# A change to a kernel

A Trainium2 kernel in Tile. Each change is traced through the code before it is run; then its result is given, and at the end why.

## The inputs

From the reference program:

~~~python
kernel_name = 'mk_pixart_seq_d1_seqx_r2_67aa4b'
~~~

The reference program's inputs, by name, type and shape:

~~~text
x: float32 [16, 1024, 512]
ctx_1024: float32 [16, 64, 512]
cond_1024: float32 [16, 512]
L0_xcond_Wq: float32 [512, 512]
L0_xcond_bq: float32 [512]
L0_xcond_Wkv: float32 [512, 1024]
L0_xcond_bkv: float32 [1024]
L0_xcond_Wp: float32 [512, 512]
L0_xcond_bp: float32 [512]
L0_xcond_Wss_q: float32 [512, 1024]
L0_xcond_bss_q: float32 [1024]
L0_xcond_Wss_kv: float32 [512, 1024]
L0_xcond_bss_kv: float32 [1024]
~~~

## The kernel

This version passes the check below.

~~~python
import math
from contextlib import ExitStack
import concourse.bass as bass
import concourse.tile as tile
from concourse import mybir
from concourse._compat import with_exitstack
from concourse.masks import make_identity
F32 = mybir.dt.float32
AF = mybir.ActivationFunctionType
ALU = mybir.AluOpType
AX = mybir.AxisListType
PSUM = bass.MemoryType.PSUM
P = 128
EPS = 1e-5
@with_exitstack
def cross_attention_block(
    ctx: ExitStack,
    tc: tile.TileContext,
    x: bass.AP,
    context: bass.AP,
    cond: bass.AP,
    w_q: bass.AP,
    b_q: bass.AP,
    w_kv: bass.AP,
    b_kv: bass.AP,
    w_p: bass.AP,
    b_p: bass.AP,
    w_ss_q: bass.AP,
    b_ss_q: bass.AP,
    w_ss_kv: bass.AP,
    b_ss_kv: bass.AP,
    out: bass.AP,
):
    nc = tc.nc
    B, LQ, H = x.shape
    LKV = context.shape[1]
    NH = 16
    DH = H // NH
    NC = H // P
    HPC = P // DH
    TB = 512
    NT = TB // P
    BPB = LQ // TB
    NB = B * BPB
    NJ = TB // 32
    HK = LKV // 2
    SCALE = 1.0 / math.sqrt(DH)
    assert H == 512 and 2 * LKV == P and BPB == 2 and NC == 4 and HPC == 4 and B == 16
    const = ctx.enter_context(tc.tile_pool(name="const", bufs=1))
    xpool = ctx.enter_context(tc.tile_pool(name="xpool", bufs=2))
    hpool = ctx.enter_context(tc.tile_pool(name="hpool", bufs=1))
    qpool = ctx.enter_context(tc.tile_pool(name="qpool", bufs=2))
    big = ctx.enter_context(tc.tile_pool(name="big", bufs=1))
    rpool = ctx.enter_context(tc.tile_pool(name="rpool", bufs=1))
    opool = ctx.enter_context(tc.tile_pool(name="opool", bufs=1))
    kvpool = ctx.enter_context(tc.tile_pool(name="kvpool", bufs=1))
    dram = ctx.enter_context(tc.tile_pool(name="dram", bufs=2, space=bass.MemoryType.DRAM))
    small = ctx.enter_context(tc.tile_pool(name="small", bufs=3))
    ps_s = ctx.enter_context(tc.tile_pool(name="ps_s", bufs=2, space=PSUM))
    ps_m = ctx.enter_context(tc.tile_pool(name="ps_m", bufs=1, space=PSUM))
    ctx.enter_context(tc.manual_schedule())
    nc.scalar.preload_act_table_set("natural_log_exp_and_others")
    ring = [0, 1, 2, 3]
    def bank(name, k=None):
        if k is None:
            k = ring.pop(0)
            ring.append(k)
        return ps_m.tile([P, TB], F32, tag=f"mm{k}", name=name)
    early = opool.tile([P, NC, TB], F32, tag="ot", name="early").rearrange("p c n -> p (c n)")
    room = [0]
    def early_tile(p, n):
        room[0] += n
        return early[:p, room[0] - n : room[0]]
    c_sb = early_tile(B, H)
    nc.sync.dma_start(c_sb, cond)
    ctx_tiles, x_tiles, r_tiles = {}, {}, {}
    def load_context(b):
        t = kvpool.tile([P, H], F32, tag="ctx", name=f"ctx_{b}")
        nc.sync.dma_start(t, context[b : b + 2].rearrange("b k h -> (b k) h"))
        ctx_tiles[b] = t
    def rows_of(a, i):
        b, s = divmod(i, BPB)
        return a[b, s * TB : (s + 1) * TB, :].rearrange("(t p) h -> p t h", p=P)
    def load_x(i):
        t = xpool.tile([P, NT, H], F32, tag="x", name=f"x_{i}")
        nc.sync.dma_start(t, rows_of(x, i))
        x_tiles[i] = t
    def load_residual(i):
        tag = "r" if i < NB - 1 else "x"
        r = xpool.tile([P, NT, H], F32, tag=tag, name=f"r_{i}")
        nc.sync.dma_start(r, rows_of(x, i))
        r_tiles[i] = r
    w_ss = {}
    def load_scale_shift(name, w):
        for j in range(2):
            t = big.tile([P, NC, H], F32, tag=f"big{len(w_ss)}", name=f"wss_{name}_{j}")
            nc.sync.dma_start(t, w[:, j * H : (j + 1) * H].rearrange("(c p) o -> p c o", p=P))
            w_ss[name, j] = t
    load_x(0)
    NBR = 6 * NC
    brow = early_tile(NBR, P)
    at = 0
    for src, n in ((b_ss_q, 2 * NC), (b_ss_kv, 2 * NC), (b_q, NC), (b_kv[0:H], NC)):
        nc.sync.dma_start(brow[at : at + n, :], src.rearrange("(r f) -> r f", f=P))
        at += n
    load_scale_shift("q", w_ss_q)
    w_q_sb = const.tile([P, NC, H], F32, name="w_q_sb")
    nc.sync.dma_start(w_q_sb, w_q.rearrange("(c p) o -> p c o", p=P))
    load_context(0)
    load_x(1)
    load_scale_shift("kv", w_ss_kv)
    w_kv_sb = const.tile([P, NC, 2 * H], F32, name="w_kv_sb")
    nc.sync.dma_start(w_kv_sb, w_kv.rearrange("(c p) o -> p c o", p=P))
    b_v_sb = const.tile([P, P], F32, name="b_v_sb")
    for c in range(NC):
        nc.sync.dma_start(
            b_v_sb[c * 32 : (c + 1) * 32, :],
            b_kv[H + c * P : H + (c + 1) * P].rearrange("(o h) -> o h", o=1).to_broadcast([32, P]),
        )
    b_p_sb = const.tile([P, H], F32, name="b_p_sb")
    w_p_sb = const.tile([P, NC, H], F32, name="w_p_sb")
    def load_projection_bias():
        nc.sync.dma_start(b_p_sb, b_p.rearrange("(o h) -> o h", o=1).to_broadcast([P, H]))
    def load_projection():
        nc.sync.dma_start(w_p_sb, w_p.rearrange("(c p) o -> p c o", p=P))
    ident = const.tile([P, P], F32, name="ident")
    make_identity(nc, ident)
    eps_sb = const.tile([P, 1], F32, name="eps_sb")
    nc.vector.memset(eps_sb, EPS)
    ln_half = const.tile([P, 1], F32, name="ln_half")
    nc.vector.memset(ln_half, -math.log(2.0))
    BW = 32
    silu_t = early_tile(P, NC * BW).rearrange("p (c b) -> p c b", c=NC)
    nc.vector.memset(silu_t, 0.0)
    pc = bank("pc")
    for c in range(NC):
        nc.tensor.transpose(
            pc[:, c * B : (c + 1) * B], c_sb[:, c * P : (c + 1) * P], ident[:B, :B]
        )
    pcv = pc[:, : NC * B].rearrange("p (c b) -> p c b", c=NC)
    den = early_tile(P, NC * B).rearrange("p (c b) -> p c b", c=NC)
    nc.scalar.activation(den, pcv, AF.Exp, scale=-1.0)
    nc.vector.tensor_scalar_add(den, den, 1.0)
    nc.vector.reciprocal(den, den)
    nc.vector.tensor_tensor(silu_t[:, :, :B], pcv, den, ALU.mult)
    bias_t = const.tile([P, NBR], F32, name="bias_t")
    bq_t = bias_t[:, 4 * NC : 5 * NC]
    bk_t = bias_t[:, 5 * NC : 6 * NC]
    def biases():
        pb = bank("pb")
        nc.tensor.transpose(pb[:, :NBR], brow, ident[:NBR, :NBR])
        nc.vector.tensor_copy(bias_t, pb[:, :NBR])
    ss, ssr = {}, {}
    def scale_shift_rows(name, h):
        pss = bank(f"pss_{name}_{h}")
        for c in range(NC):
            for p in range(NC):
                nc.tensor.matmul(
                    pss[32 * p : 32 * p + 32, :P],
                    lhsT=silu_t[:, c, :],
                    rhs=w_ss[name, h][:, c, p * P : (p + 1) * P],
                    start=(c == 0),
                    stop=(c == NC - 1),
                )
        ssr[name, h] = early_tile(P, P)
        nc.vector.tensor_copy(ssr[name, h], pss[:, :P])
    def scale_shift(name, off, h):
        pst = bank(f"pst_{name}_{h}")
        nc.tensor.transpose(pst[:, :P], ssr.pop((name, h)), ident)
        if h == 0:
            ss[name] = const.tile([P, 2 * NC, BW], F32, name=f"ss_{name}")
        at = h * NC
        t = ss[name][:, at : at + NC, :]
        nc.vector.tensor_tensor(
            t,
            pst[:, :P].rearrange("f (p b) -> f p b", p=NC),
            bias_t[:, off + at : off + at + NC].unsqueeze(2).to_broadcast([P, NC, BW]),
            ALU.add,
        )
        if h == 0:
            nc.vector.tensor_scalar_add(t, t, 1.0)
    def row_stats(mv, r):
        bs = small.tile([P, 6], F32, tag="bs", name="bs")
        nc.vector.bn_stats(bs, r)
        nc.vector.bn_aggr(mv, bs)
    def rstd_of(mv, n, tag, apart):
        most = NT + 1 if tag == "q" else 1
        rstd = small.tile([P, 2, most], F32, tag=f"rstd{tag}", name=f"rstd{tag}")
        work = small.tile([P, 4, most], F32, tag=f"work{tag}", name=f"work{tag}")
        whole, rstd, work = rstd, rstd[:, :, :n], work[:, :, :n]
        half, w, ve, minus = (work[:, k, :] for k in range(4))
        mean, var = mv[:, :, 0], mv[:, :, 1]
        nc.scalar.activation(half, var, AF.Ln, bias=eps_sb)
        nc.scalar.activation(half, half, AF.Exp, scale=-0.5, bias=ln_half)
        if apart:
            nc.scalar.activation(w, half, AF.Square, scale=2.0)
            nc.scalar.activation(ve, var, AF.Identity, bias=eps_sb)
            nc.scalar.mul(minus, mean, -1.0)
            nc.gpsimd.tensor_tensor(w, ve, w, ALU.mult)
            nc.gpsimd.tensor_scalar(w, w, -1.0, 3.0, ALU.mult, ALU.add)
            nc.gpsimd.tensor_tensor(rstd[:, 0, :], w, half, ALU.mult)
            nc.gpsimd.tensor_tensor(rstd[:, 1, :], rstd[:, 0, :], minus, ALU.mult)
        else:
            tt = nc.vector.scalar_tensor_tensor
            tt(w, half, -4.0, half, ALU.mult, ALU.mult)
            tt(w, var, EPS, w, ALU.add, ALU.mult)
            tt(rstd[:, 0, :], w, 3.0, half, ALU.add, ALU.mult)
            tt(rstd[:, 1, :], rstd[:, 0, :], -1.0, mean, ALU.mult, ALU.mult)
        return whole
    q_mv, q_rstd, kv_rstd = {}, {}, {}
    def q_stats(i, ts=range(NT), kvb=None):
        if ts[0] == 0:
            q_mv[i] = small.tile([P, NT + 1, 2], F32, tag="mvq", name=f"mvq_{i}")
        for t in ts:
            row_stats(q_mv[i][:, t, :], x_tiles[i][:, t, :])
        if kvb is not None:
            row_stats(q_mv[i][:, NT, :], ctx_tiles[kvb])
    def q_scale(i, kvb=None):
        n = NT if kvb is None else NT + 1
        q_rstd[i] = rstd_of(q_mv.pop(i)[:, :n, :], n, "q", i > 1)
        if kvb is not None:
            kv_rstd[kvb] = (q_rstd[i], NT)
    kv_mv = {}
    def kv_stats(b):
        kv_mv[b] = small.tile([P, 1, 2], F32, tag="mvk", name=f"mvk_{b}")
        row_stats(kv_mv[b][:, 0, :], ctx_tiles[b])
    def kv_scale(b):
        kv_rstd[b] = (rstd_of(kv_mv.pop(b), 1, "k", b > 0), 0)
    def normalise(dst, src, rstd, j):
        nc.scalar.activation(
            dst, src, AF.Identity, bias=rstd[:, 1, j : j + 1], scale=rstd[:, 0, j : j + 1]
        )
    def hidden(i, ts):
        for t in ts:
            normalise(x_tiles[i][:, t, :], x_tiles[i][:, t, :], q_rstd[i], t)
    def residual(i, ts=range(NT)):
        for t in ts:
            nc.gpsimd.tensor_add(r_tiles[i][:, t, :], r_tiles[i][:, t, :], b_p_sb)
    k_tiles, v_tiles, xk_tiles, hk_tiles = {}, {}, {}, {}
    def context_hidden(b):
        hk = kvpool.tile([P, H], F32, tag="hk", name=f"hk_{b}")
        normalise(hk, ctx_tiles.pop(b), *kv_rstd.pop(b))
        hk_tiles[b] = hk
    def spare(name):
        return ps_s.tile([P, 2, TB], F32, tag="s", name=name)[:, 0, :]
    def context_turned(b, pt):
        hk = hk_tiles.pop(b)
        for c in range(NC):
            nc.tensor.transpose(pt[:, c * P : (c + 1) * P], hk[:, c * P : (c + 1) * P], ident)
        xk_tiles[b] = kvpool.tile([P, NC, P], F32, tag="xk", name=f"xk_{b}")
    pkt_tiles = {}
    def context_scaled(b):
        pkt_tiles[b] = spare(f"pkt_{b}")
        context_turned(b, pkt_tiles[b])
    def by_batch(t):
        return t.rearrange("p c (j k) -> p c j k", j=2)
    def of_batches(b, at):
        t = ss["kv"][:, at : at + NC, b : b + 2]
        return t.unsqueeze(3).to_broadcast([P, NC, 2, LKV])
    def context_scale(b):
        pt = pkt_tiles.pop(b).rearrange("p (c k) -> p c k", c=NC)
        nc.vector.tensor_tensor(by_batch(xk_tiles[b]), by_batch(pt), of_batches(b, 0), ALU.mult)
    def context_shift(b):
        xk = by_batch(xk_tiles[b])
        nc.gpsimd.tensor_tensor(xk, xk, of_batches(b, NC), ALU.add)
    def context_features(b):
        pt = bank(f"pkt_{b}")
        context_turned(b, pt)
        xk = xk_tiles[b]
        sk = ss["kv"]
        for c in range(NC):
            for j in range(2):
                at = c * P + j * LKV
                nc.scalar.activation(
                    xk[:, c, j * LKV : (j + 1) * LKV],
                    pt[:, at : at + LKV],
                    AF.Identity,
                    scale=sk[:, c, b + j : b + j + 1],
                    bias=sk[:, NC + c, b + j : b + j + 1],
                )
    pk_tiles = {}
    def key_products(b, pk):
        xk = xk_tiles[b]
        pk_tiles[b] = pk
        for o in range(NC):
            for c in range(NC):
                nc.tensor.matmul(
                    pk[:, o * P : (o + 1) * P],
                    lhsT=w_kv_sb[:, c, o * P : (o + 1) * P],
                    rhs=xk[:, c, :],
                    start=(c == 0),
                    stop=(c == NC - 1),
                )
    def key_tiles(b):
        pk = pk_tiles.pop(b)
        kt = kvpool.tile([P, NC, P], F32, tag="kt", name=f"kt_{b}", bufs=2)
        nc.vector.tensor_tensor(
            kt,
            pk.rearrange("p (c k) -> p c k", c=NC),
            bk_t.unsqueeze(2).to_broadcast([P, NC, P]),
            ALU.add,
        )
        for j in range(2):
            k_tiles[b + j] = kt[:, :, j * LKV : (j + 1) * LKV]
    pv_tiles = {}
    def keys(b):
        key_products(b, bank(f"pk_{b}"))
        key_tiles(b)
    def value_products(b, pv=None):
        xk = xk_tiles.pop(b)
        pv = bank(f"pv_{b}") if pv is None else pv
        pv = pv.rearrange("p (j z f) -> p j z f", j=2, z=2)
        for j in range(2):
            for z in range(2):
                at = j * LKV + z * HK
                for k in range(NC):
                    for c in range(NC):
                        nc.tensor.matmul(
                            pv[c * 32 : (c + 1) * 32, j, z, :],
                            lhsT=xk[:, k, at : at + HK],
                            rhs=w_kv_sb[:, k, H + c * P : H + (c + 1) * P],
                            start=(k == 0),
                            stop=(k == NC - 1),
                        )
        pv_tiles[b] = pv
    def value_tiles(b):
        pv = pv_tiles.pop(b)
        for j in range(2):
            vt = kvpool.tile([P, 2, P], F32, tag="vt", name=f"vt_{b + j}", bufs=4)
            nc.vector.tensor_tensor(
                vt, pv[:, j], b_v_sb.unsqueeze(1).to_broadcast([P, 2, P]), ALU.add
            )
            v_tiles[b + j] = vt
    xt_tiles, qt_tiles, wq_tiles, ht_tiles = {}, {}, {}, {}
    bqs = const.tile([P, NC, BW], F32, name="bqs")
    bqs_rows = early_tile(P, P)
    def query_bias_rows():
        pbq = bank("pbq")
        for c in range(NC):
            for o in range(NC):
                nc.tensor.matmul(
                    pbq[32 * o : 32 * o + 32, :P],
                    lhsT=ss["q"][:, NC + c, :],
                    rhs=w_q_sb[:, c, o * P : (o + 1) * P],
                    start=(c == 0),
                    stop=(c == NC - 1),
                )
        nc.vector.tensor_copy(bqs_rows, pbq[:, :P])
    def query_bias():
        pbt = bank("pbt")
        nc.tensor.transpose(pbt[:, :P], bqs_rows, ident)
        nc.vector.tensor_tensor(
            bqs,
            pbt[:, :P].rearrange("p (o b) -> p o b", o=NC),
            bq_t.unsqueeze(2).to_broadcast([P, NC, BW]),
            ALU.add,
        )
    def query_weights(b):
        t = qpool.tile([P, NC, H], F32, tag="wq", name=f"wq_{b}")
        for c in range(NC):
            scale = ss["q"][:, c, b : b + 1]
            if b == 0 and c % 2:
                nc.vector.tensor_scalar_mul(t[:, c, :], w_q_sb[:, c, :], scale)
            else:
                nc.scalar.mul(t[:, c, :], w_q_sb[:, c, :], scale)
        wq_tiles[b] = t
    def turn(i, ts):
        if ts[0] == 0:
            ht_tiles[i] = hpool.tile([P, 4, NC, NT, 32], F32, tag="ht", name=f"ht_{i}")
        for t in ts:
            nc.vector.transpose(
                ht_tiles[i][:, :, :, t, :].rearrange("p k c b -> p c k b"),
                x_tiles[i][:, t, :].rearrange("p (c k b) -> p c k b", c=NC, k=4),
            )
        if ts[-1] == NT - 1:
            x_tiles.pop(i)
    def move(i):
        ht = ht_tiles.pop(i)
        xt = qpool.tile([P, 4, NC, NT * 32], F32, tag="xt", name=f"xt_{i}")
        for k in range(4):
            for g in range(4):
                (nc.scalar if i == 1 and k > 1 else nc.sync).dma_start(
                    xt[32 * k : 32 * k + 32, g],
                    ht[32 * g : 32 * g + 32, k].rearrange("p c t b -> p c (t b)"),
                )
        xt_tiles[i] = xt
    def first_features(ts):
        if 0 in ts:
            xt_tiles[0] = qpool.tile([P, 4, NC, P], F32, tag="xt", name="xt_0")
        for t in ts:
            pt = bank(f"pxt_{t}")
            for c in range(NC):
                nc.tensor.transpose(
                    pt[:, c * P : (c + 1) * P], x_tiles[0][:, t, c * P : (c + 1) * P], ident
                )
            dst = xt_tiles[0][:, t].rearrange("p c n -> p (c n)")
            if t % 2:
                nc.vector.tensor_copy(dst, pt)
            else:
                nc.scalar.copy(dst, pt)
        if ts[-1] == NT - 1:
            x_tiles.pop(0)
    pq_tiles = {}
    def queries(i, o, later=False):
        xt, b = xt_tiles[i], i // BPB
        w = wq_tiles.get(b, w_q_sb)
        if o == 0:
            tag = "vb" if i in (1, 3) else "qt"
            qt_tiles[i] = qpool.tile([P, NC, TB], F32, tag=tag, name=f"qt_{i}", bufs=1)
        pq = bank(f"pq_{i}_{o}")
        for c in range(NC):
            nc.tensor.matmul(
                pq.rearrange("p (g n) -> p g n", g=4),
                lhsT=w[:, c, o * P : (o + 1) * P],
                rhs=xt[:, :, c, :],
                start=(c == 0),
                stop=(c == NC - 1),
            )
        pq_tiles[i, o] = pq
        if not later:
            queried(i, o)
    def queried(i, o):
        pq, b = pq_tiles.pop((i, o)), i // BPB
        dst = qt_tiles[i][:, o, :]
        if i > 0:
            dst = dst.rearrange("p (t g b) -> p g t b", t=NT, g=4)
            pq = pq.rearrange("p (g t b) -> p g t b", g=4, t=NT)
        bias = bqs[:, o, b : b + 1] if b in wq_tiles else bq_t[:, o : o + 1]
        nc.scalar.activation(dst, pq, AF.Identity, bias=bias)
    def scale_features(i, cs=range(NC)):
        xt, b = xt_tiles[i], i // BPB
        for c in cs:
            nc.scalar.activation(
                xt[:, :, c, :],
                xt[:, :, c, :],
                AF.Identity,
                scale=ss["q"][:, c, b : b + 1],
                bias=ss["q"][:, NC + c, b : b + 1],
            )
    HO, HT, HC = H // 2, TB // 2, NC // 2
    sums_of = {}
    def query_half(m, k):
        return w_q_sb[:, k * HC : (k + 1) * HC, m * HO : (m + 1) * HO]
    def query_weight_sums():
        t = qpool.tile([P, 4, HC, HO], F32, tag="wq", name="wq_sums")
        sums_of["wq"] = t
        tt = nc.gpsimd.tensor_tensor
        tt(t[:, 0], query_half(1, 0), query_half(1, 1), ALU.add)
        tt(t[:, 1], t[:, 0], query_half(0, 0), ALU.subtract)
        tt(t[:, 2], query_half(0, 0), query_half(1, 0), ALU.subtract)
        tt(t[:, 3], query_half(0, 1), t[:, 1], ALU.subtract)
    def feature_half(i, k, n):
        return xt_tiles[i][:, 2 * n : 2 * n + 2, k * HC : (k + 1) * HC, :]
    def feature_sums(i):
        if "xt" not in sums_of:
            sums_of["xt"] = qpool.tile([P, 4, 2, HC, P], F32, tag="wq", name="xt_sums")
        t = sums_of["xt"]
        tt = nc.gpsimd.tensor_tensor
        b12 = feature_half(i, 0, 1)
        tt(t[:, 0], feature_half(i, 1, 1), b12, ALU.subtract)
        tt(b12, b12, feature_half(i, 0, 0), ALU.subtract)
        tt(t[:, 1], feature_half(i, 1, 1), b12, ALU.subtract)
        tt(t[:, 2], feature_half(i, 1, 0), t[:, 1], ALU.subtract)
    qa = {}
    def query_product(i, n):
        w, t = sums_of["wq"], sums_of["xt"]
        a, x = {
            1: (query_half(0, 0), feature_half(i, 0, 0)),
            2: (query_half(0, 1), feature_half(i, 1, 0)),
            3: (w[:, 3], feature_half(i, 1, 1)),
            4: (query_half(1, 1), t[:, 2]),
            5: (w[:, 0], feature_half(i, 0, 1)),
            6: (w[:, 1], t[:, 1]),
            7: (w[:, 2], t[:, 0]),
        }[n]
        k = 0 if n in (1, 6, 5, 3) else 1
        new = n in (1, 7)
        if new:
            qa[k] = bank(f"pq_{i}_{n}", k)
        for m in range(2):
            for c in range(HC):
                nc.tensor.matmul(
                    qa[k][:, m * HT : (m + 1) * HT].rearrange("p (g n) -> p g n", g=2),
                    lhsT=a[:, c, m * P : (m + 1) * P],
                    rhs=x[:, :, c, :],
                    start=new and m == 0 and c == 0,
                    stop=c == HC - 1,
                    skip_group_check=True,
                )
    def query_seed(i):
        qa[1] = bank(f"pq_{i}_2", 1)
        nc.scalar.copy(qa[1], qa[0])
    def query_places(i, n, k, m):
        pq = qa[k][:, m % 2 * HT : (m % 2 + 1) * HT]
        dst = qt_tiles[i][:, m, :].rearrange("p (t g b) -> p g t b", t=NT, g=4)
        return (
            pq.rearrange("p (g t b) -> p g t b", g=2, t=NT),
            dst[:, 2 * n : 2 * n + 2],
        )
    def query_out(i, n):
        k, m, h = {2: (1, 0, 0), 6: (0, 1, 0), 7: (1, 1, 1), 3: (0, 0, 1)}[n]
        if n == 2:
            qt_tiles[i] = qpool.tile([P, NC, TB], F32, tag="qt", name=f"qt_{i}", bufs=1)
        for o in (2 * m, 2 * m + 1):
            src, dst = query_places(i, h, k, o)
            nc.scalar.activation(dst, src, AF.Identity, bias=bq_t[:, o : o + 1])
    def query_added(i, n):
        k, h = {5: (0, 1), 4: (1, 0)}[n]
        for o in (2, 3):
            src, dst = query_places(i, h, k, o)
            nc.vector.tensor_tensor(dst, src, dst, ALU.add)
    s_tiles, m_tiles = {}, {}
    def scores(i, z, crossed=False):
        kt, qt = k_tiles[i // BPB], qt_tiles[i]
        pss = [ps_s.tile([P, 2, TB], F32, tag="s", name=f"ps_{i}_{z}_{e}") for e in range(2)]
        for r in range(HPC):
            rows = slice(32 * r, 32 * r + 32)
            for c in range(NC):
                nc.tensor.matmul(
                    pss[r // 2][32 * c : 32 * c + 32, r % 2, :],
                    lhsT=kt[rows, c, z * HK : (z + 1) * HK],
                    rhs=qt[rows, c, :],
                    start=True,
                    stop=True,
                )
        if z == 0:
            m_tiles[i] = small.tile([P, 2, HPC, NJ], F32, tag="m2", name=f"m2_{i}")
        s_sb = big.tile([P, HPC, TB], F32, tag=f"big{i % 2 * 2 + z}", name=f"s_{i}_{z}")
        def maximum(e):
            nc.vector.tensor_reduce(
                m_tiles[i][:, z, 2 * e : 2 * e + 2, :],
                pss[e].rearrange("p r (j a) -> p r j a", a=32),
                AX.X,
                ALU.max,
                apply_transpose=True,
            )
        def copied(e):
            nc.scalar.copy(s_sb[:, 2 * e : 2 * e + 2, :], pss[e])
        for step in (
            ((maximum, 0), (copied, 1), (maximum, 1), (copied, 0))
            if crossed
            else ((maximum, 0), (copied, 0), (maximum, 1), (copied, 1))
        ):
            step[0](step[1])
        s_tiles[i, z] = s_sb
    def both(dst, src, op):
        nc.vector.tensor_reduce(dst, src.rearrange("p z r j -> p (r j) z"), AX.X, op)
    def spread(i, src, name, other=False):
        if other:
            t = qpool.tile([P, 4, NC, NT * 32], F32, tag="xt", name=name)
            t = t.rearrange("p g c n -> p (g c n)")
        else:
            t = rpool.tile([P, HPC * TB], F32, tag="spread", name=name)
        nc.vector.transpose(t, src.unsqueeze(2).to_broadcast([P, HPC * NJ, 32]))
        return t.rearrange("p (r q) -> p r q", r=HPC)
    mb_tiles = {}
    def maxima(i):
        m = small.tile([P, HPC * NJ], F32, tag="m", name=f"m_{i}")
        both(m, m_tiles.pop(i), ALU.max)
        mb_tiles[i] = spread(i, m, f"mb_{i}", other=i == NB - 1)
    def subtract(i, eng=nc.gpsimd, zs=(0, 1)):
        for z in zs:
            eng.tensor_tensor(s_tiles[i, z], s_tiles[i, z], mb_tiles[i], ALU.subtract)
    l_tiles = {}
    def weights(i, z):
        p = s_tiles[i, z]
        nc.scalar.activation(p, p, AF.Exp, scale=SCALE)
    def sums(i, z):
        if z == 0:
            l_tiles[i] = small.tile([P, 2, HPC, NJ], F32, tag="l2", name=f"l2_{i}")
        nc.vector.tensor_reduce(
            l_tiles[i][:, z],
            s_tiles[i, z].rearrange("p r (j a) -> p r j a", a=32),
            AX.X,
            ALU.add,
            apply_transpose=True,
        )
    vb_tiles = {}
    def inverse(i):
        v = small.tile([P, HPC * NJ], F32, tag="v", name=f"v_{i}")
        both(v, l_tiles.pop(i), ALU.add)
        nc.vector.reciprocal(v, v)
        vb_tiles[i] = spread(i, v, f"vb_{i}", other=i in (1, NB - 1))
    def divide(i, eng=nc.gpsimd):
        vb = vb_tiles.pop(i)
        for z in range(2):
            eng.tensor_tensor(s_tiles[i, z], s_tiles[i, z], vb, ALU.mult)
    sum_tiles, lt_tiles, vt_rows = {}, {}, {}
    def total(i):
        t = big.tile([P, HPC, TB], F32, tag=f"big{(i + 1) % 2 * 2}", name=f"sum_{i}")
        nc.gpsimd.tensor_tensor(t, s_tiles[i, 0], s_tiles[i, 1], ALU.add)
        sum_tiles[i] = t
    def row_total(i):
        lt_tiles[i] = small.tile([P, HPC, NJ], F32, tag="lt", name=f"lt_{i}")
        nc.vector.tensor_reduce(
            lt_tiles[i],
            sum_tiles.pop(i).rearrange("p r (j a) -> p r j a", a=32),
            AX.X,
            ALU.add,
            apply_transpose=True,
        )
    def inverse_rows(i):
        lt = lt_tiles.pop(i)
        nc.vector.reciprocal(lt, lt)
        v = small.tile([P, NC, NJ], F32, tag="vr", name=f"vr_{i}")
        d = dram.tile([NC, 32, HPC, NJ], F32, tag="lt", name=f"ltd_{i}")
        nc.sync.dma_start(d.rearrange("c a r j -> (c a) r j"), lt)
        for r in range(HPC):
            nc.sync.dma_start(v[32 * r : 32 * r + 32], d[:, :, r, :].rearrange("c a j -> a c j"))
        vt_rows[i] = v
    def spread_rows(i):
        v = vt_rows.pop(i).rearrange("p c j -> p (c j)")
        t = qpool.tile([P, NC, TB], F32, tag="vb", name=f"vb_{i}", bufs=1)
        nc.vector.transpose(
            t.rearrange("p c q -> p (c q)"), v.unsqueeze(2).to_broadcast([P, NC * NJ, 32])
        )
        vb_tiles[i] = t
    def divided(i):
        vb = vb_tiles.pop(i)
        ot_tiles[i] = opool.tile([P, NC, TB], F32, tag="ot", name=f"ot_{i}")
        for e in range(2):
            cs = slice(2 * e, 2 * e + 2)
            nc.vector.tensor_tensor(ot_tiles[i][:, cs, :], po_tiles[i][e], vb[:, cs, :], ALU.mult)
    po_tiles, ot_tiles = {}, {}
    def mix(i, apart=True):
        vt = v_tiles[i // BPB]
        if apart:
            pairs = [ps_s.tile([P, 2, TB], F32, tag="s", name=f"po_{i}_{e}") for e in range(2)]
            po = [pairs[c // 2][:, c % 2, :] for c in range(NC)]
            po_tiles[i] = pairs
        else:
            po = [bank(f"po_{i}_{c}") for c in range(NC)]
            po_tiles[i] = po
        for z in range(2):
            p = s_tiles.pop((i, z))
            for c in range(NC):
                rows = slice(32 * c, 32 * c + 32)
                for r in range(HPC):
                    nc.tensor.matmul(
                        po[c][32 * r : 32 * r + 32, :],
                        lhsT=vt[rows, z, 32 * r : 32 * r + 32],
                        rhs=p[rows, r, :],
                        start=(z == 0),
                        stop=(z == 1),
                    )
    def mixed(i, es=(0, 1)):
        if es[0] == 0:
            if i == NB - 2:
                ot = hpool.tile([P, 4, NC, NT, 32], F32, tag="ht", name=f"ot_{i}")
                ot_tiles[i] = ot.rearrange("p k c t b -> p k (c t b)")
            else:
                ot_tiles[i] = opool.tile([P, NC, TB], F32, tag="ot", name=f"ot_{i}")
        n = NC // len(po_tiles[i])
        for e in es:
            for c in range(2 * e, 2 * e + 2, n):
                dst = ot_tiles[i][:, c : c + n, :] if n > 1 else ot_tiles[i][:, c, :]
                nc.scalar.copy(dst, po_tiles[i][c // n])
    pp_tiles = {}
    def project(i, t, later=False):
        pp = bank(f"pp_{i}_{t}")
        for c in range(NC):
            nc.tensor.matmul(
                pp,
                lhsT=ot_tiles[i][:, c, t * P : (t + 1) * P],
                rhs=w_p_sb[:, c, :],
                start=(c == 0),
                stop=(c == NC - 1),
            )
        pp_tiles[i, t] = pp
        if not later:
            projected(i, t)
    def projected(i, t):
        r = r_tiles[i]
        nc.vector.tensor_add(r[:, t, :], pp_tiles.pop((i, t)), r[:, t, :])
        nc.sync.dma_start(rows_of(out, i)[:, t, :], r[:, t, :])
        if t == NT - 1:
            r_tiles.pop(i)
    WT = const.tile([P, 4, HC, HO], F32, name="WT")
    def half_weights(k, o):
        return w_p_sb[:, k * HC : (k + 1) * HC, o * HO : (o + 1) * HO]
    def weight_sums():
        tt = nc.gpsimd.tensor_tensor
        tt(WT[:, 0], half_weights(0, 1), half_weights(1, 1), ALU.add)
        tt(WT[:, 1], WT[:, 0], half_weights(0, 0), ALU.subtract)
        tt(WT[:, 2], half_weights(0, 0), half_weights(0, 1), ALU.subtract)
        tt(WT[:, 3], half_weights(1, 0), WT[:, 1], ALU.subtract)
        tt(b_diff, b_second, b_first, ALU.subtract)
    b_first, b_second = b_p_sb[:, :HO], b_p_sb[:, HO:]
    b_diff = const.tile([P, HO], F32, name="b_diff")
    acc = {}
    def biased(i, k):
        acc[k] = bank(f"pp_{i}_{k}", k)
        b = b_first if k == 2 else b_diff
        b = b.unsqueeze(1).to_broadcast([P, 2, HO])
        nc.scalar.copy(acc[k].rearrange("p (t h) -> p t h", t=2), b)
    s1_tiles, s2_tiles = {}, {}
    def half_rows(i, m, k):
        return ot_tiles[i][:, k * HC : (k + 1) * HC, m * HT : (m + 1) * HT]
    def row_sums(i, n):
        tt = nc.gpsimd.tensor_tensor
        if n == 0:
            s1_tiles[i] = opool.tile([P, HC, HT], F32, tag="s1", name=f"s1_{i}")
            tt(s1_tiles[i], half_rows(i, 1, 0), half_rows(i, 0, 0), ALU.subtract)
            tt(half_rows(i, 1, 0), half_rows(i, 1, 1), half_rows(i, 1, 0), ALU.subtract)
        else:
            s2_tiles[i] = opool.tile([P, HC, HT], F32, tag="s2", name=f"s2_{i}")
            tt(s2_tiles[i], half_rows(i, 1, 1), s1_tiles[i], ALU.subtract)
            tt(half_rows(i, 0, 1), half_rows(i, 0, 1), s2_tiles[i], ALU.subtract)
    def product(i, n):
        rows, cols = {
            1: (lambda: half_rows(i, 0, 0), half_weights(0, 0)),
            2: (lambda: half_rows(i, 0, 1), half_weights(1, 0)),
            3: (lambda: half_rows(i, 1, 1), WT[:, 3]),
            4: (lambda: half_rows(i, 0, 1), half_weights(1, 1)),
            5: (lambda: s1_tiles.pop(i), WT[:, 0]),
            6: (lambda: s2_tiles.pop(i), WT[:, 1]),
            7: (lambda: half_rows(i, 1, 0), WT[:, 2]),
        }[n]
        rows = rows()
        k = 2 if n in (1, 6, 5, 3) else 3
        if n == 2:
            acc[k] = bank(f"pp_{i}_{n}", k)
        for t in range(2):
            for c in range(HC):
                nc.tensor.matmul(
                    acc[k][:, t * HO : (t + 1) * HO],
                    lhsT=rows[:, c, t * P : (t + 1) * P],
                    rhs=cols[:, c, :],
                    start=n == 2 and t == 0 and c == 0,
                    stop=c == HC - 1,
                    skip_group_check=True,
                )
    def added(i, n):
        m, o = {1: (0, 0), 2: (0, 0), 6: (0, 1), 7: (1, 1), 5: (1, 1), 4: (0, 1), 3: (1, 0)}[n]
        r = r_tiles[i][:, 2 * m : 2 * m + 2, o * HO : (o + 1) * HO]
        k = 2 if n in (1, 6, 5, 3) else 3
        nc.vector.tensor_add(r, acc[k].rearrange("p (t h) -> p t h", t=2), r)
        if n in (3, 4):
            nc.sync.dma_start(
                rows_of(out, i)[:, 2 * m : 2 * m + 2, :], r_tiles[i][:, 2 * m : 2 * m + 2, :]
            )
        if n == 3:
            r_tiles.pop(i)
    q_stats(0)
    q_scale(0)
    hidden(0, range(NT))
    biases()
    scale_shift_rows("q", 0)
    first_features((0, 1))
    scale_shift("q", 0, 0)
    scale_shift_rows("q", 1)
    first_features((2,))
    scale_shift("q", 0, 1)
    first_features((3,))
    query_weights(0)
    query_bias_rows()
    kv_stats(0)
    kv_scale(0)
    queries(0, 0, later=True)
    context_hidden(0)
    query_bias()
    queried(0, 0)
    q_stats(1)
    q_scale(1)
    hidden(1, (0, 1))
    queries(0, 1)
    hidden(1, (2, 3))
    load_x(2)
    load_residual(0)
    load_projection_bias()
    for h in range(2):
        scale_shift_rows("kv", h)
    turn(1, range(NT))
    move(1)
    load_projection()
    load_x(3)
    queries(0, 2)
    for h in range(2):
        scale_shift("kv", 2 * NC, h)
    context_features(0)
    q_stats(2)
    q_scale(2)
    queries(0, 3)
    keys(0)
    hidden(2, range(NT))
    scores(0, 0)
    turn(2, range(NT))
    move(2)
    load_context(2)
    load_x(4)
    load_residual(1)
    residual(0)
    value_products(0)
    scores(0, 1)
    maxima(0)
    subtract(0, nc.vector, (0,))
    value_tiles(0)
    subtract(0, nc.vector, (1,))
    queries(1, 0)
    query_weights(1)
    queries(1, 1)
    weights(0, 0)
    queries(1, 2)
    weights(0, 1)
    sums(0, 0)
    queries(1, 3)
    query_weight_sums()
    sums(0, 1)
    inverse(0)
    divide(0)
    scores(1, 0)
    queries(2, 0)
    q_stats(3)
    queries(2, 1)
    q_scale(3)
    scores(1, 1)
    maxima(1)
    subtract(1)
    queries(2, 2)
    hidden(3, (0, 1))
    mix(0, apart=False)
    mixed(0)
    hidden(3, (2, 3))
    queries(2, 3)
    turn(3, range(NT))
    move(3)
    kv_stats(2)
    q_stats(4)
    project(0, 0)
    weights(1, 0)
    sums(1, 0)
    project(0, 1)
    weights(1, 1)
    residual(1)
    load_x(5)
    q_scale(4)
    kv_scale(2)
    scores(2, 0)
    sums(1, 1)
    inverse(1)
    divide(1)
    project(0, 2)
    context_hidden(2)
    hidden(4, (0, 1))
    scores(2, 1)
    maxima(2)
    subtract(2)
    weight_sums()
    hidden(4, (2, 3))
    project(0, 3)
    queries(3, 0)
    queries(3, 1)
    queries(3, 2)
    turn(4, range(NT))
    load_residual(2)
    move(4)
    mix(1)
    mixed(1)
    q_stats(5)
    weights(2, 0)
    queries(3, 3)
    project(1, 0)
    sums(2, 0)
    weights(2, 1)
    project(1, 1)
    sums(2, 1)
    inverse(2)
    divide(2)
    q_scale(5)
    context_features(2)
    scale_features(4)
    project(1, 2)
    load_x(6)
    scores(3, 0, crossed=True)
    project(1, 3)
    ring[:] = [0, 1]
    scores(3, 1)
    maxima(3)
    subtract(3)
    queries(4, 0)
    load_residual(3)
    hidden(5, (0, 1))
    biased(2, 2)
    mix(2)
    mixed(2)
    hidden(5, (2, 3))
    q_stats(6)
    turn(5, range(NT))
    move(5)
    q_scale(6)
    row_sums(2, 0)
    load_x(7)
    queries(4, 1)
    product(2, 1)
    added(2, 1)
    product(2, 2)
    weights(3, 0)
    added(2, 2)
    biased(2, 3)
    weights(3, 1)
    total(3)
    queries(4, 2)
    keys(2)
    hidden(6, range(NT))
    scale_features(5)
    row_sums(2, 1)
    turn(6, range(NT))
    load_x(8)
    product(2, 7)
    q_stats(7)
    value_products(2)
    value_tiles(2)
    row_total(3)
    inverse_rows(3)
    queries(4, 3)
    feature_sums(5)
    move(6)
    q_scale(7)
    for i in range(4, NB - 2):
        a, b, n, f = i - 1, i - 2, i + 1, i + 2
        kvb = i // 4 * 2 + 2
        kv = i % 4 if kvb < B else None
        if kv == 0:
            load_context(kvb)
        scores(i, 0, crossed=True)
        product(b, 6)
        added(b, 6)
        query_product(n, 1)
        query_seed(n)
        added(b, 7)
        scores(i, 1)
        product(b, 5)
        added(b, 5)
        maxima(i)
        subtract(i)
        product(b, 4)
        if i + 3 < NB:
            hidden(i + 3, (0, 1, 2))
        query_product(n, 2)
        query_out(n, 2)
        product(b, 3)
        spread_rows(a)
        if i + 3 < NB:
            hidden(i + 3, (3,))
        added(b, 4)
        added(b, 3)
        biased(a, 2)
        load_residual(i)
        mix(a)
        divided(a)
        row_sums(a, 0)
        query_product(n, 6)
        weights(i, 0)
        query_out(n, 6)
        if kv == 1:
            context_hidden(kvb)
        scale_features(f, (0, 1))
        product(a, 1)
        if i + 4 < NB:
            q_stats(i + 4, (0,))
        added(a, 1)
        product(a, 2)
        if i + 4 < NB:
            q_stats(i + 4, (1,))
        added(a, 2)
        weights(i, 1)
        total(i)
        query_product(n, 7)
        query_out(n, 7)
        biased(a, 3)
        scale_features(f, (2, 3))
        row_sums(a, 1)
        if kv == 1:
            context_scaled(kvb)
        if kv == 2:
            key_products(kvb, spare(f"pk_{kvb}"))
        if kv == 3:
            value_products(kvb, spare(f"pv_{kvb}"))
        if i + 3 < NB:
            turn(i + 3, range(NT))
        if i + 5 < NB:
            load_x(i + 5)
        elif i == NB - 3:
            load_residual(NB - 1)
        query_product(n, 5)
        query_added(n, 5)
        if i + 4 < NB:
            q_stats(i + 4, (2,))
        if kv == 1:
            context_scale(kvb)
        if kv == 2:
            key_tiles(kvb)
        if kv == 3:
            value_tiles(kvb)
        query_product(n, 4)
        query_added(n, 4)
        if i + 4 < NB:
            q_stats(i + 4, (3,), kvb=kvb if kv == 0 else None)
        query_product(n, 3)
        query_out(n, 3)
        if f < NB - 1:
            feature_sums(f)
        else:
            residual(i)
        product(a, 7)
        row_total(i)
        inverse_rows(i)
        if i + 3 < NB:
            move(i + 3)
        if i + 4 < NB:
            q_scale(i + 4, kvb=kvb if kv == 0 else None)
        if kv == 1:
            context_shift(kvb)
    y, z = NB - 2, NB - 1
    residual(z)
    scores(y, 0, crossed=True)
    product(y - 2, 6)
    added(y - 2, 6)
    added(y - 2, 7)
    scores(y, 1)
    product(y - 2, 5)
    added(y - 2, 5)
    maxima(y)
    subtract(y, nc.vector)
    queries(z, 0)
    product(y - 2, 4)
    product(y - 2, 3)
    spread_rows(y - 1)
    added(y - 2, 4)
    added(y - 2, 3)
    ring[:] = [1, 2, 3, 0]
    load_residual(y)
    mix(y - 1)
    divided(y - 1)
    weights(y, 0)
    queries(z, 1)
    sums(y, 0)
    weights(y, 1)
    residual(y)
    queries(z, 2)
    sums(y, 1)
    queries(z, 3)
    inverse(y)
    divide(y)
    scores(z, 0)
    project(y - 1, 0)
    scores(z, 1)
    maxima(z)
    project(y - 1, 1)
    subtract(z, nc.vector)
    project(y - 1, 2, later=True)
    mix(y)
    weights(z, 0)
    mixed(y, (0,))
    weights(z, 1)
    mixed(y, (1,))
    sums(z, 0)
    projected(y - 1, 2)
    sums(z, 1)
    inverse(z)
    divide(z, nc.vector)
    project(y - 1, 3)
    project(y, 0)
    project(y, 1)
    project(y, 2)
    mix(z)
    mixed(z)
    project(y, 3)
    for t in range(NT):
        project(z, t)
_INS = [
    "x",
    "ctx_1024",
    "cond_1024",
    "L0_xcond_Wq",
    "L0_xcond_bq",
    "L0_xcond_Wkv",
    "L0_xcond_bkv",
    "L0_xcond_Wp",
    "L0_xcond_bp",
    "L0_xcond_Wss_q",
    "L0_xcond_bss_q",
    "L0_xcond_Wss_kv",
    "L0_xcond_bss_kv",
]
_OUTS = [((16, 1024, 512), "float32")]
def kernel(**inputs):
    import numpy as _np
    import concourse.bacc as _bacc
    import concourse.tile as _tile
    from concourse import mybir as _mybir
    from concourse.bass_utils import run_bass_kernel_spmd as _run
    nc = _bacc.Bacc("TRN2", target_bir_lowering=False, num_devices=1)
    arrays, args = {}, []
    for name in _INS:
        a = _np.ascontiguousarray(inputs[name])
        arrays[f"in_{name}_dram"] = a
        args.append(nc.dram_tensor(f"in_{name}_dram", a.shape, _mybir.dt.from_np(a.dtype), kind="ExternalInput").ap())
    for i, (shape, dtype) in enumerate(_OUTS):
        dt = _mybir.dt.from_np(_np.dtype(dtype))
        args.append(nc.dram_tensor(f"out_{i}_dram", shape, dt, kind="ExternalOutput").ap())
    with _tile.TileContext(nc) as tc:
        cross_attention_block(tc, *args)
    r = _run(nc, [arrays], core_ids=[0])
    return r.results[0]["out_0_dram"]
~~~

## The check

Each version is built for the chip and then run in the instruction-level simulator with its race detector on. The run must end, and the outputs must be finite and agree with the reference within bounds. A version can fail by a data race, a semaphore race, a deadlock, NaN or inf, wrong values, a read of memory that it has not written, or a refusal by the build. The simulator fills memory that was never written with NaN and refuses most reads of bytes that still belong to an earlier tile. Tile gives a tile its slot at its first write; tiles of one tag take their slots in the order in which the code first writes them, while other ready work may be reordered; a deadlock over slots is found when the kernel is built.

## Change 1, to the kernel above

~~~diff
--- before.py
+++ after.py
@@ -82,7 +82,7 @@
         b, s = divmod(i, BPB)
         return a[b, s * TB : (s + 1) * TB, :].rearrange("(t p) h -> p t h", p=P)
     def load_x(i):
-        t = xpool.tile([P, NT, H], F32, tag="x", name=f"x_{i}")
+        t = xpool.tile([P, NT, H], F32, tag="r" if i == 3 else "x", name=f"x_{i}")
         nc.sync.dma_start(t, rows_of(x, i))
         x_tiles[i] = t
     def load_residual(i):
@@ -112,11 +112,10 @@
     w_kv_sb = const.tile([P, NC, 2 * H], F32, name="w_kv_sb")
     nc.sync.dma_start(w_kv_sb, w_kv.rearrange("(c p) o -> p c o", p=P))
     b_v_sb = const.tile([P, P], F32, name="b_v_sb")
-    for c in range(NC):
-        nc.sync.dma_start(
-            b_v_sb[c * 32 : (c + 1) * 32, :],
-            b_kv[H + c * P : H + (c + 1) * P].rearrange("(o h) -> o h", o=1).to_broadcast([32, P]),
-        )
+    def load_value_bias():
+        for c in range(NC):
+            b = b_kv[H + c * P : H + (c + 1) * P].rearrange("(o h) -> o h", o=1)
+            nc.sync.dma_start(b_v_sb[c * 32 : (c + 1) * 32, :], b.to_broadcast([32, P]))
     b_p_sb = const.tile([P, H], F32, name="b_p_sb")
     w_p_sb = const.tile([P, NC, H], F32, name="w_p_sb")
     def load_projection_bias():
@@ -217,7 +216,7 @@
             row_stats(q_mv[i][:, NT, :], ctx_tiles[kvb])
     def q_scale(i, kvb=None):
         n = NT if kvb is None else NT + 1
-        q_rstd[i] = rstd_of(q_mv.pop(i)[:, :n, :], n, "q", i > 1)
+        q_rstd[i] = rstd_of(q_mv.pop(i)[:, :n, :], n, "q", i > 3)
         if kvb is not None:
             kv_rstd[kvb] = (q_rstd[i], NT)
     kv_mv = {}
@@ -366,7 +365,8 @@
         wq_tiles[b] = t
     def turn(i, ts):
         if ts[0] == 0:
-            ht_tiles[i] = hpool.tile([P, 4, NC, NT, 32], F32, tag="ht", name=f"ht_{i}")
+            pool, tag = (big, "big2") if i == 2 else (hpool, "ht")
+            ht_tiles[i] = pool.tile([P, 4, NC, NT, 32], F32, tag=tag, name=f"ht_{i}")
         for t in ts:
             nc.vector.transpose(
                 ht_tiles[i][:, :, :, t, :].rearrange("p k c b -> p c k b"),
@@ -379,7 +379,7 @@
         xt = qpool.tile([P, 4, NC, NT * 32], F32, tag="xt", name=f"xt_{i}")
         for k in range(4):
             for g in range(4):
-                (nc.scalar if i == 1 and k > 1 else nc.sync).dma_start(
+                (nc.gpsimd if i < 4 and k % 2 else nc.sync).dma_start(
                     xt[32 * k : 32 * k + 32, g],
                     ht[32 * g : 32 * g + 32, k].rearrange("p c t b -> p c (t b)"),
                 )
@@ -404,9 +404,6 @@
     def queries(i, o, later=False):
         xt, b = xt_tiles[i], i // BPB
         w = wq_tiles.get(b, w_q_sb)
-        if o == 0:
-            tag = "vb" if i in (1, 3) else "qt"
-            qt_tiles[i] = qpool.tile([P, NC, TB], F32, tag=tag, name=f"qt_{i}", bufs=1)
         pq = bank(f"pq_{i}_{o}")
         for c in range(NC):
             nc.tensor.matmul(
@@ -421,6 +418,9 @@
             queried(i, o)
     def queried(i, o):
         pq, b = pq_tiles.pop((i, o)), i // BPB
+        if o == 0:
+            tag = "vb" if i == 1 else "qt"
+            qt_tiles[i] = qpool.tile([P, NC, TB], F32, tag=tag, name=f"qt_{i}", bufs=1)
         dst = qt_tiles[i][:, o, :]
         if i > 0:
             dst = dst.rearrange("p (t g b) -> p g t b", t=NT, g=4)
@@ -580,7 +580,7 @@
         v = small.tile([P, HPC * NJ], F32, tag="v", name=f"v_{i}")
         both(v, l_tiles.pop(i), ALU.add)
         nc.vector.reciprocal(v, v)
-        vb_tiles[i] = spread(i, v, f"vb_{i}", other=i in (1, NB - 1))
+        vb_tiles[i] = spread(i, v, f"vb_{i}", other=i == NB - 1)
     def divide(i, eng=nc.gpsimd):
         vb = vb_tiles.pop(i)
         for z in range(2):
@@ -599,6 +599,9 @@
             ALU.add,
             apply_transpose=True,
         )
+    def halves_total(i):
+        lt_tiles[i] = small.tile([P, HPC, NJ], F32, tag="lt", name=f"lt_{i}")
+        both(lt_tiles[i].rearrange("p r j -> p (r j)"), l_tiles.pop(i), ALU.add)
     def inverse_rows(i):
         lt = lt_tiles.pop(i)
         nc.vector.reciprocal(lt, lt)
@@ -754,6 +757,9 @@
     first_features((3,))
     query_weights(0)
     query_bias_rows()
+    load_x(2)
+    load_value_bias()
+    load_x(3)
     kv_stats(0)
     kv_scale(0)
     queries(0, 0, later=True)
@@ -765,15 +771,12 @@
     hidden(1, (0, 1))
     queries(0, 1)
     hidden(1, (2, 3))
-    load_x(2)
-    load_residual(0)
-    load_projection_bias()
     for h in range(2):
         scale_shift_rows("kv", h)
     turn(1, range(NT))
     move(1)
     load_projection()
-    load_x(3)
+    load_projection_bias()
     queries(0, 2)
     for h in range(2):
         scale_shift("kv", 2 * NC, h)
@@ -781,139 +784,180 @@
     q_stats(2)
     q_scale(2)
     queries(0, 3)
-    keys(0)
+    key_products(0, bank("pk_0"))
     hidden(2, range(NT))
-    scores(0, 0)
-    turn(2, range(NT))
+    q_stats(3)
+    turn(2, (0,))
+    key_tiles(0)
+    turn(2, (1, 2, 3))
     move(2)
+    load_x(4)
+    load_residual(0)
     load_context(2)
-    load_x(4)
-    load_residual(1)
-    residual(0)
+    q_scale(3)
+    hidden(3, range(NT))
     value_products(0)
+    value_tiles(0)
+    scores(0, 0, crossed=True)
+    queries(1, 0)
+    turn(3, (0, 1))
     scores(0, 1)
     maxima(0)
-    subtract(0, nc.vector, (0,))
-    value_tiles(0)
-    subtract(0, nc.vector, (1,))
-    queries(1, 0)
+    turn(3, (2, 3))
+    subtract(0, nc.vector)
+    queries(1, 1)
     query_weights(1)
-    queries(1, 1)
+    weight_sums()
+    queries(1, 2)
     weights(0, 0)
-    queries(1, 2)
+    queries(1, 3)
+    move(3)
+    load_x(5)
+    load_residual(1)
     weights(0, 1)
+    query_weight_sums()
+    ring[:] = [0, 1]
     sums(0, 0)
-    queries(1, 3)
-    query_weight_sums()
+    scores(1, 0, crossed=True)
     sums(0, 1)
-    inverse(0)
-    divide(0)
-    scores(1, 0)
+    halves_total(0)
+    inverse_rows(0)
     queries(2, 0)
-    q_stats(3)
-    queries(2, 1)
-    q_scale(3)
     scores(1, 1)
     maxima(1)
     subtract(1)
+    queries(2, 1)
     queries(2, 2)
-    hidden(3, (0, 1))
-    mix(0, apart=False)
-    mixed(0)
-    hidden(3, (2, 3))
+    biased(0, 2)
+    mix(0)
+    spread_rows(0)
+    divided(0)
+    weights(1, 0)
     queries(2, 3)
-    turn(3, range(NT))
-    move(3)
-    kv_stats(2)
-    q_stats(4)
-    project(0, 0)
-    weights(1, 0)
+    weights(1, 1)
+    row_sums(0, 0)
+    q_stats(4, kvb=2)
+    q_scale(4, kvb=2)
+    product(0, 1)
+    added(0, 1)
+    product(0, 2)
+    added(0, 2)
+    row_sums(0, 1)
     sums(1, 0)
-    project(0, 1)
-    weights(1, 1)
-    residual(1)
-    load_x(5)
-    q_scale(4)
-    kv_scale(2)
-    scores(2, 0)
+    scores(2, 0, crossed=True)
+    biased(0, 3)
+    hidden(4, (0, 1))
+    queries(3, 0, later=True)
     sums(1, 1)
-    inverse(1)
-    divide(1)
-    project(0, 2)
-    context_hidden(2)
-    hidden(4, (0, 1))
+    halves_total(1)
+    inverse_rows(1)
     scores(2, 1)
+    queried(3, 0)
+    hidden(4, (2, 3))
     maxima(2)
     subtract(2)
-    weight_sums()
-    hidden(4, (2, 3))
-    project(0, 3)
-    queries(3, 0)
+    product(0, 7)
     queries(3, 1)
+    turn(4, range(NT))
+    move(4)
+    load_x(6)
+    added(0, 7)
+    product(0, 6)
+    added(0, 6)
+    product(0, 5)
+    added(0, 5)
+    product(0, 4)
+    added(0, 4)
+    product(0, 3)
+    added(0, 3)
+    load_residual(2)
+    biased(1, 2)
+    mix(1)
+    spread_rows(1)
+    divided(1)
+    context_hidden(2)
     queries(3, 2)
-    turn(4, range(NT))
-    load_residual(2)
-    move(4)
-    mix(1)
-    mixed(1)
+    weights(2, 0)
+    row_sums(1, 0)
     q_stats(5)
-    weights(2, 0)
     queries(3, 3)
-    project(1, 0)
-    sums(2, 0)
     weights(2, 1)
-    project(1, 1)
-    sums(2, 1)
-    inverse(2)
-    divide(2)
+    total(2)
     q_scale(5)
     context_features(2)
     scale_features(4)
-    project(1, 2)
-    load_x(6)
+    product(1, 1)
+    added(1, 1)
+    product(1, 2)
+    added(1, 2)
+    row_sums(1, 1)
+    biased(1, 3)
+    feature_sums(4)
+    row_total(2)
+    inverse_rows(2)
     scores(3, 0, crossed=True)
-    project(1, 3)
-    ring[:] = [0, 1]
+    product(1, 7)
+    query_product(4, 1)
+    query_seed(4)
+    added(1, 7)
     scores(3, 1)
+    hidden(5, (0, 1, 2))
+    product(1, 6)
+    added(1, 6)
     maxima(3)
     subtract(3)
-    queries(4, 0)
+    query_product(4, 2)
+    query_out(4, 2)
+    product(1, 5)
+    added(1, 5)
+    product(1, 4)
+    product(1, 3)
+    hidden(5, (3,))
+    spread_rows(2)
+    added(1, 4)
+    added(1, 3)
+    biased(2, 2)
     load_residual(3)
-    hidden(5, (0, 1))
-    biased(2, 2)
     mix(2)
-    mixed(2)
-    hidden(5, (2, 3))
-    q_stats(6)
+    divided(2)
+    row_sums(2, 0)
     turn(5, range(NT))
     move(5)
-    q_scale(6)
-    row_sums(2, 0)
     load_x(7)
-    queries(4, 1)
+    query_product(4, 6)
+    weights(3, 0)
+    query_out(4, 6)
+    q_stats(6)
     product(2, 1)
     added(2, 1)
     product(2, 2)
-    weights(3, 0)
     added(2, 2)
-    biased(2, 3)
+    q_scale(6)
     weights(3, 1)
     total(3)
-    queries(4, 2)
-    keys(2)
+    query_product(4, 7)
+    query_out(4, 7)
+    biased(2, 3)
+    row_sums(2, 1)
+    key_products(2, spare("pk_2"))
     hidden(6, range(NT))
-    scale_features(5)
-    row_sums(2, 1)
+    query_product(4, 5)
+    query_added(4, 5)
+    key_tiles(2)
     turn(6, range(NT))
     load_x(8)
+    query_product(4, 4)
+    query_added(4, 4)
+    scale_features(5)
+    value_products(2, spare("pv_2"))
+    q_stats(7)
+    value_tiles(2)
+    query_product(4, 3)
+    query_out(4, 3)
+    feature_sums(5)
     product(2, 7)
-    q_stats(7)
-    value_products(2)
-    value_tiles(2)
     row_total(3)
     inverse_rows(3)
-    queries(4, 3)
-    feature_sums(5)
     move(6)
     q_scale(7)
     for i in range(4, NB - 2):
~~~

### Trace

1. Hunks in order.
- `load_x`: x_3 moves from tag "x" to tag "r" (xpool, 2 slots per tag).
- b_v_sb's four DMAs become `load_value_bias()`.
- `q_scale`: the gpsimd path runs only for i > 3.
- `turn`: ht_2 uses big/"big2".
- `move`: for i < 4, odd k is issued from gpsimd.
- `queries`/`queried`: qt is created in `queried`; only qt_1 uses "vb".
- `inverse`: vb_1 no longer takes an xt slot.
- `halves_total` is new.
- Prologue: blocks 0, 1 and 2 use mix, `spread_rows`, `divided` and seven products; block 4's queries use `query_product`; `ring` becomes [0, 1] after `queries(1, 3)`; pk_2 and pv_2 use `spare`.

2. xpool. Tag "x" order is x_0, x_1, x_2, x_4, x_5, x_6, x_7, x_8. x_2 needs x_0, finished in `first_features((3,))`, written before `load_x(2)`. x_4 needs turn(1), x_5 turn(2), x_6 turn(4), x_7 turn(5), x_8 turn(6); each turn precedes its load. Tag "r" order is x_3, r_0, r_1, r_2, r_3, then r_4 in the loop. r_1 needs turn(3,(2,3)), which precedes `load_residual(1)`. r_2 follows `added(0, 3)`, r_3 follows `added(1, 3)`, and r_4 follows `added(2, 3)` in trip i=4. No slot waits on a later line.

3. Does ht_2 collide in big2? wss_kv_0 is 4·512 floats and ht_2 is 4·4·4·32 = 2048 floats, the same 8 KiB. wss_kv_0 is last read in `scale_shift_rows("kv", 0)`, before turn(2,(0,)). s_1_0 takes big2 after move(2). sum_2 takes tag (2+1)%2*2 = 2 after mix(1) consumed s_1_0; s_3_0 follows `row_total(2)`. sum_3 takes big0 after mix(2), and s_4_0 follows `row_total(3)`. ht_3 follows move(1), ht_4 follows move(3). Split turns create at ts[0]==0 and pop at ts[-1]==3, once each.

4. qpool. xt_2 waits for queries(0,3), xt_3 for queries(1,3), xt_4 for queries(2,3), xt_5 for queries(3,3), xt_6 for `query_product(4, 3)`; every move is later. Tag wq: wq_sums follows queries(1,3), the last reader of wq_0; xt_sums first appears in `feature_sums(4)`, after queries(3,3), the last reader of wq_1. Tag qt: qt_0, qt_2 after scores(0,1), qt_3 in `queried(3, 0)` after scores(2,1), qt_4 in `query_out(4, 2)` after scores(3,1). Had qt_3 been made in `queries(3, 0, later=True)`, it would still only be written in `queried`. Tag vb: qt_1 until scores(1,1), then vb_0, vb_1, vb_2, each released by `divided`.

5. Score PSUM: two slots of two banks. mix(0) follows the readers of scores(1,1); divided(0) precedes scores(2,0). Likewise mix(1)/divided(1) precede scores(3,0). After divided(2), pk_2 and pv_2 take single slots and are read by `key_tiles(2)` and `value_tiles(2)` before scores(4,0).

6. Are written bits set where `product(0, 1)` adds onto the seed of `biased(0, 2)`? The Trainium skill's PSUM page says ScalarE writes leave bits alone, and a start matmul clears the whole bank on its quadrants. Ring calls by hand: pc 0, pb 1, pss_q_0 2, pxt_0 3, pxt_1 0, pst 1, pss_q_1 2, pxt_2 3, pst 0, pxt_3 1, pbq 2, pq_0_0 3, pbt 0, pq_0_1 1, pss_kv 2 and 3, pq_0_2 0, pst_kv 1 and 2, pkt_0 3, pq_0_3 0, pk_0 1, pv_0 2, pq_1_0 3, pq_1_1 0, pq_1_2 1, pq_1_3 2. pv_0 would have left only its last 128 columns marked, but pq_1_3 then covers all 512 columns on 128 partitions. The seed is accumulated onto as intended.

7. The same question for bank 1 and `query_seed(4)`. With ring [0, 1], queries(2,*) use 0,1,0,1 and queries(3,*) 0,1,0,1. pkt_2 takes bank 0. Bank 1's last writer is pq_3_3, all 512 columns, so `query_product(4, 2)` adds. `query_product(4, 1)` starts bank 0 itself. For n=5, product 7 of block 4 starts bank 1 and fills both halves. Bank 3 is started by product 2, whose second half overwrites on clear bits, before each `biased(i, 3)`.

8. Product order, block 0: 1, 2, row_sums 1, bias 3, then 7, 6, 5, 4, 3. `added(0, 7)` precedes product 4 in acc[3]; added 6 precedes product 5 in acc[2]. C11 receives b_diff + b_first = b_second, C01 likewise, C00 and C10 b_first. r_0 and r_1 have no `residual`, so the bias enters once. b_diff comes from `weight_sums()`, after both loads. `row_sums(0, 1)` changes half_rows(0,1) after product 2 reads it. Store m=0 follows 1, 2, 6, 4; store m=1 follows 7, 5, 3. Block 1 keeps this with added 4 after product 3, different banks. Block 2 passes 6, 5, 4, 3 to trip i=4.

9. Query block 4: scale_features(4), feature_sums(4), then 1, seed, 2, out, 6, out, 7, out, 5, added, 4, added, 3, out: the loop's sequence. feature_sums(5) rewrites xt_sums after its readers.

10. `halves_total`: l2 is [P,2,4,16]; `both` reduces z into lt as [P,64], the layout `row_total` gives. Sums precede mix(0) and mix(1), and no `divide` remains there, so normalisation occurs once in `divided`. For block 2, total(2) reads both halves before mix(2).

11. Statistics: i=2 and 3 take the vector formula, equal algebra. `q_stats(4, kvb=2)` follows load_context(2); n=5 fits most=5; `context_hidden(2)` reads column 4 before the rstdq slot rotates at q_scale(7). kv_rstd[2] exists before its pop.

12. Gpsimd DMAs: fp32 to fp32, SBUF to SBUF, no transpose, legal on SWDGE; they write xt rows disjoint from sync's. The DMA page gives no order between two DMAs; Tile's tracked semaphores cover ht before the move and xt before the matmul. At gpsimd's head, move(2) waits for turn(2) and queries(0,3), neither behind later gpsimd work. Middle trip i=16 and last trip i=29 are unchanged; block 31 still gets tag qt.

13. Weighing: no slot inversion, missing producer or doubled bias was found. The riskiest new access is the accumulation onto `biased(0, 2)` in bank 2, closed by `queries(1, 3)` immediately preceding `ring[:] = [0, 1]` among bank-2 writers. The forecast is a pass; residual doubt lies in the long reordering.

Verdict before the run: it passes the check (chance of passing: 88 in 100).

### Result

The version passed the check. It also gave the right result on a Trainium2 chip.

## Why change 1 passed

A near version deadlocked:

~~~text
DeadlockException: Deadlock detected!
Tile ot_1_1040 (needed by I-1041, InstTensorTensor from kernel.py::626) is waiting for a slot of tag 'ot' of pool 'opool' (bufs=1); all of that tag's slots are held by ot_0_830.
Tile pp_1_2_1084 (needed by I-1085, InstTensorCopy from kernel.py::698) is waiting for a slot of tag 'mm2' of pool 'ps_m' (bufs=1); all of that tag's slots are held by pp_0_2_792.
If the tiles on a line above must be live at the same time, raise bufs= for their tag or give some of them another tag.
  line 1146, in kernel: with _tile.TileContext(nc) as tc:
~~~

From that version to this one:

~~~diff
--- before.py
+++ after.py
@@ -839,10 +839,10 @@
     q_stats(4, kvb=2)
     q_scale(4, kvb=2)
-    row_sums(0, 1)
     product(0, 1)
     added(0, 1)
-    sums(1, 0)
     product(0, 2)
     added(0, 2)
+    row_sums(0, 1)
+    sums(1, 0)
     scores(2, 0, crossed=True)
     biased(0, 3)
@@ -863,15 +863,8 @@
     load_x(6)
     added(0, 7)
-    mix(1)
     product(0, 6)
     added(0, 6)
-    spread_rows(1)
-    divided(1)
-    context_hidden(2)
-    queries(3, 2)
-    weights(2, 0)
     product(0, 5)
     added(0, 5)
-    q_stats(5)
     product(0, 4)
     added(0, 4)
@@ -880,10 +873,16 @@
     load_residual(2)
     biased(1, 2)
+    mix(1)
+    spread_rows(1)
+    divided(1)
+    context_hidden(2)
+    queries(3, 2)
+    weights(2, 0)
     row_sums(1, 0)
+    q_stats(5)
     queries(3, 3)
     weights(2, 1)
     total(2)
     q_scale(5)
-    row_sums(1, 1)
     context_features(2)
     scale_features(4)
@@ -892,4 +891,5 @@
     product(1, 2)
     added(1, 2)
+    row_sums(1, 1)
     biased(1, 3)
     feature_sums(4)
~~~

The tightest place is `opool` tag "ot" with `bufs=1`. `divided(1)` makes and first writes ot_1, while block 0 still reads ot_0: `product(0, 4)` takes `half_rows(i, 0, 1)` and `product(0, 3)` takes `half_rows(i, 1, 1)`. Here `mix(1)`, `spread_rows(1)` and `divided(1)` stand after both products, so every reader of ot_0 comes before the write that needs its slot.

The near version had `divided(1)` between `added(0, 6)` and `product(0, 5)`. Its first message line says this: ot_1, needed by I-1041, an InstTensorTensor as in `divided`, waits for the slot held by ot_0. A likely closed path is that `product(0, 3)` writes bank 2, which `added(0, 5)` must first read, and `added(0, 5)` stands behind `divided(1)` on VectorE, whose instructions `tc.manual_schedule()` keeps in the order written.

The second line, pp_1_2 waiting for mm2 held by pp_0_2, is likely a consequence. `biased(1, 2)` already stood after `added(0, 3)`, the last reader of pp_0_2, and that read was itself stuck behind `divided(1)`. The rule of one slot comes from the code and the message. The near version gave no program.

The trace in hindsight. The pass was forecast rightly, but the deciding place was not tested. Step 12 looks at tag "ot" only as far as "early's last user precedes ot_0", and step 5 places `divided(1)` against `scores(3, 0)` but not against `product(0, 4)` and `product(0, 3)`, which read ot_0. Step 8 gives the product order without the slot. Recounted and sound: the ring walk to pq_1_3 in bank 2, the x, r, xt and wq orders, and the bias sums. The run settles the doubt about the long reordering; the chip result was right too.

To carry over. When a reordering interleaves two blocks that share a tag with `bufs=1`, check that each tile's first write comes after the last read of the tile before it, and that no such read depends on work queued behind that write.
